# A change to a kernel

A Trainium2 kernel in Tile for eight cores. Each change is traced through the code before it is run; then its result is given, and at the end why.

## The inputs

From the reference program:

~~~python
kernel_name = 'mk_sandwich_d1_jaxref_r4_4ada02'
~~~

The reference program's inputs, by name, type and shape, before any split over the cores:

~~~text
L0_attn_x: bfloat16 [2, 2048, 256]
L0_attn_g: bfloat16 [1]
L0_attn_uv_w: bfloat16 [1152, 256]
L0_attn_gamma: bfloat16 [2, 128]
L0_attn_beta: bfloat16 [2, 128]
L0_attn_w_rel: bfloat16 [511]
L0_attn_o_w: bfloat16 [256, 512]
L0_attn_res_scale: bfloat16 [256]
L0_ffn_gate_weight: bfloat16 [32, 256]
L0_ffn_e_score_correction_bias: bfloat16 [32]
L0_ffn_experts_gate_up: bfloat16 [32, 256, 256]
L0_ffn_experts_down: bfloat16 [32, 256, 128]
L0_ffn_shared_gate_w: bfloat16 [256, 256]
L0_ffn_shared_up_w: bfloat16 [256, 256]
L0_ffn_shared_down_w: bfloat16 [256, 256]
~~~

## The kernel

This version passes the check below.

~~~python
import numpy as np
import ml_dtypes
from contextlib import ExitStack
from concourse import mybir, bass, masks
from concourse.libnrt import PhysicalAddress, get_dma_mask_from_physical, logical_to_physical_core_id
BF = mybir.dt.bfloat16
F = mybir.dt.float32
AF = mybir.ActivationFunctionType
OP = mybir.AluOpType
AX = mybir.AxisListType
L, D, E, S, NE, I, T = 2048, 256, 512, 128, 32, 128, 512
P = 128
NEG = -1e30
CT = ((0,), (1,), (2,), (3,))
CN = (128, 128, 128, 128)
def input_shard_spec():
    return {"L0_attn_x": ("core_a", ("core_b", "hbm"), None)}
def _rope_table():
    half = S // 2
    freq = (10000.0 ** (np.arange(half) / half)).astype(np.float32)
    pos = np.arange(L, dtype=np.float32)
    ang = (pos[:, None] * freq[None]).astype(np.float32).astype(np.float64)
    c, s = np.cos(ang), np.sin(ang)
    t = np.concatenate([c, s, -s], 1).reshape(4, 4, P, 192)
    tab = np.ascontiguousarray(t.transpose(0, 2, 1, 3)).reshape(4, P, 768)
    flat = np.ascontiguousarray(np.concatenate([c, s], 1).reshape(4, 512, 128).transpose(0, 2, 1))
    return tab.astype(ml_dtypes.bfloat16), flat.astype(ml_dtypes.bfloat16)
def _targets(arm):
    me = arm.logical % 4
    out = []
    for d in range(1, 4):
        dst = logical_to_physical_core_id(arm.logical - me + (me ^ d), arm.node_id_4, trn_type="TRN2")
        mask = get_dma_mask_from_physical(arm.pa.phys, dst)
        assert mask == 0xFFFF and dst // 8 == arm.pa.phys // 8
        out.append((dst, mask))
    return out
def kernel(tc, ins, outs):
    nc = tc.nc
    tab, flat = _rope_table()
    cs_d = nc.inline_tensor(tab, name="ropetab")
    cst_d = nc.inline_tensor(flat, name="ropeflat")
    flag_d = nc.inline_tensor(np.repeat(np.array([[0.0], [0.0], [0.0], [1.0]] * 2, dtype=np.float32), P, 1), name="qflag")
    rev_d = nc.dram_tensor("wext", [1024], BF)
    comb_d = [nc.dram_tensor("combd%d" % i, [NE, n], BF) for i, n in enumerate(CN)]
    xb = ins["L0_attn_x"][0]
    uvw = ins["L0_attn_uv_w"]
    def bcast1(ap, n):
        return ap.rearrange("(o a) -> o a", o=1).to_broadcast([P, n])
    with ExitStack() as es:
        cst = es.enter_context(tc.tile_pool(name="cst", bufs=1))
        work = es.enter_context(tc.tile_pool(name="work", bufs=2))
        work3 = es.enter_context(tc.tile_pool(name="work3", bufs=4))
        psA = es.enter_context(tc.tile_pool(name="psA", bufs=4, space=bass.MemoryType.PSUM))
        psB = es.enter_context(tc.tile_pool(name="psB", bufs=2, space=bass.MemoryType.PSUM))
        psC = es.enter_context(tc.tile_pool(name="psC", bufs=2, space=bass.MemoryType.PSUM))
        def bankA(dt=F):
            return psA.tile([P, 512 if dt == F else 1024], dt, name="bankA", tag="bankA")
        def bankB(dt=F):
            return psB.tile([P, 512 if dt == F else 1024], dt, name="bankB", tag="bankB")
        def bankC(dt=F):
            return psC.tile([P, 512 if dt == F else 1024], dt, name="bankC", tag="bankC")
        uvT = cst.tile([P, 2, 1152], BF, name="uvT")
        xo = cst.tile([P, 4, D], BF, name="xo")
        csq = cst.tile([P, 4, 192], BF, name="csq")
        csT = cst.tile([P, 512], BF, name="csT")
        ident = cst.tile([P, P], BF, name="ident")
        gb = cst.tile([P, 2, 2, S], BF, name="gb")
        gsc = cst.tile([P, 1], BF, name="gsc")
        w510 = cst.tile([P, 1], BF, name="w510")
        flg = cst.tile([P, 1], F, name="flg")
        rsc = cst.tile([P, D], BF, name="rsc")
        ebias = cst.tile([P, NE], BF, name="ebias")
        Tb = cst.tile([P, 896], BF, name="Tb")
        w4 = cst.tile([P, 4], BF, name="w4")
        xv = xb.rearrange("(t p) h -> p t h", p=P)
        nc.sync.dma_start(out=xo[:, 0:2, :], in_=xv[:, 0:2, :])
        nc.scalar.dma_start(out=xo[:, 2:4, :], in_=xv[:, 2:4, :])
        nc.sync.dma_start_transpose(out=uvT[:], in_=uvw[:, :])
        nc.gpsimd.dma_start(out=gsc[:], in_=bcast1(ins["L0_attn_g"][:], 1))
        nc.gpsimd.dma_start(out=gb[:, 0], in_=ins["L0_attn_gamma"][:, :].rearrange("(o a) s -> o a s", o=1).to_broadcast([P, 2, S]))
        nc.gpsimd.dma_start(out=gb[:, 1], in_=ins["L0_attn_beta"][:, :].rearrange("(o a) s -> o a s", o=1).to_broadcast([P, 2, S]))
        pid = nc.scalar.partition_id()
        quarter = nc.scalar.snap(pid % 4)
        nc.scalar.dma_start(out=csq[:], in_=cs_d[bass.ds(quarter, 1), :, :].rearrange("o p (t s) -> p (o t) s", t=4))
        nc.scalar.dma_start(out=csT[:], in_=cst_d[bass.ds(quarter, 1), :, :].rearrange("o p t -> p (o t)"))
        nc.scalar.dma_start(out=w510[:], in_=bcast1(ins["L0_attn_w_rel"][510:511], 1))
        nc.scalar.dma_start(out=flg[:], in_=flag_d[bass.ds(pid, 1), :].rearrange("o p -> p o"))
        owT = cst.tile([P, 4, D], BF, name="owT")
        gtT = cst.tile([P, 2, NE], BF, name="gtT")
        sgT = cst.tile([P, 2, 256], BF, name="sgT")
        suT = cst.tile([P, 2, 256], BF, name="suT")
        sdT = cst.tile([P, 2, 256], BF, name="sdT")
        guT = cst.tile([P, 2, 8192], BF, name="guT")
        dnT = cst.tile([P, 8192], BF, name="dnT")
        def late_loads():
            guf = ins["L0_ffn_experts_gate_up"][:, :, :].rearrange("e i h -> (e i) h")
            dnf = ins["L0_ffn_experts_down"][:, :, :].rearrange("e h i -> (e h) i")
            def gu(c):
                r = slice(c * 2048, (c + 1) * 2048)
                nc.sync.dma_start_transpose(out=guT[:, :, r], in_=guf[r, :])
            def dn(c):
                r = slice(c * 2048, (c + 1) * 2048)
                nc.sync.dma_start_transpose(out=dnT[:, r].rearrange("p (o f) -> p o f", o=1), in_=dnf[r, :])
            nc.sync.dma_start_transpose(out=owT[:], in_=ins["L0_attn_o_w"][:, :])
            nc.sync.dma_start_transpose(out=gtT[:], in_=ins["L0_ffn_gate_weight"][:, :])
            gu(0)
            nc.sync.dma_start_transpose(out=sgT[:], in_=ins["L0_ffn_shared_gate_w"][:, :])
            nc.sync.dma_start_transpose(out=suT[:], in_=ins["L0_ffn_shared_up_w"][:, :])
            gu(1)
            gu(2)
            nc.sync.dma_start_transpose(out=sdT[:], in_=ins["L0_ffn_shared_down_w"][:, :])
            gu(3)
            for c in range(4):
                dn(c)
        mhalf = cst.tile([P, 8], F, name="mhalf")
        ones = cst.tile([P, P], BF, name="ones")
        nc.vector.memset(ones[:], 1.0)
        isq = float(1.0 / np.sqrt(np.float32(S)))
        bk = cst.tile([P, 1], F, name="bk")
        wf = cst.tile([P, 1], F, name="wf")
        cnt = [0]
        def small(n):
            cnt[0] += 1
            return cst.tile([P, n], F, name="sm%d" % cnt[0])
        def stats(srcs):
            n = len(srcs)
            cnt[0] += 1
            mv = cst.tile([P, n, 2], F, name="mv%d" % cnt[0])
            st = work.tile([P, n, 6], F, name="bnst%d" % n)
            for k, s in enumerate(srcs):
                nc.vector.bn_stats(st[:, k, :], s)
            for k in range(n):
                nc.vector.bn_aggr(mv[:, k, :], st[:, k, :])
            return mv
        def rms_scale(var, n):
            a, b, r = small(n), small(n), small(n)
            nc.vector.tensor_scalar(a[:], var, scalar1=1e-5, scalar2=1e-10, op0=OP.add, op1=OP.mult)
            nc.vector.tensor_tensor(a[:], a[:], var, op=OP.max)
            nc.gpsimd.tensor_tensor(b[:], a[:], mhalf[:, 0:n], op=OP.pow)
            nc.vector.tensor_scalar(r[:], b[:], scalar1=gsc[:, 0:1], scalar2=None, op0=OP.mult)
            return r
        def ln_scale(var, n):
            a, r = small(n), small(n)
            nc.vector.tensor_scalar(a[:], var, scalar1=1e-5, scalar2=None, op0=OP.add)
            nc.gpsimd.tensor_tensor(r[:], a[:], mhalf[:, 0:n], op=OP.pow)
            return r
        def shift(mv, r, n):
            b = small(n)
            nc.vector.scalar_tensor_tensor(b[:], mv[:, :, 0], -1.0, r[:], op0=OP.mult, op1=OP.mult)
            return b
        def normed(out, src, r, b, k):
            nc.scalar.activation(out, src, AF.Identity, scale=r[:, k:k + 1], bias=b[:, k:k + 1])
        tabs = {}
        Bd = cst.tile([P, 2, 2, 64], BF, name="Bd")
        def rope_table(a):
            g_ = gb[:, 0, a:a + 1, :].to_broadcast([P, 4, S])
            gc, gs = (cst.tile([P, 4, S], BF, name="rope%s%d" % (x, a)) for x in "cs")
            nc.vector.tensor_tensor(gc[:].rearrange("p t (o s) -> p t o s", o=2), g_.rearrange("p t (o s) -> p t o s", o=2),
                                    csq[:, :, 0:64].rearrange("p t (o s) -> p t o s", o=1).to_broadcast([P, 4, 2, 64]), op=OP.mult)
            nc.vector.tensor_tensor(gs[:], g_, csq[:, :, 64:192], op=OP.mult)
            tabs[a] = gc, gs
        def beta_table():
            b4 = gb[:, 1].rearrange("p a (o s) -> p a o s", o=2)
            lo, hi = slice(0, 64), slice(64, 128)
            one = ident[lo, lo].rearrange("p (x o s) -> p x o s", x=1, o=1).to_broadcast([64, 2, 2, 64])
            nc.vector.tensor_tensor(Bd[lo], b4[lo], one, op=OP.mult)
            two = ident[hi, hi].rearrange("p (x s) -> p x s", x=1).to_broadcast([64, 2, 64])
            nc.vector.scalar_tensor_tensor(Bd[hi, :, 0, :], b4[hi, :, 1, :], -1.0, two, op0=OP.mult, op1=OP.mult)
            nc.vector.tensor_tensor(Bd[hi, :, 1, :], b4[hi, :, 0, :], two, op=OP.mult)
        def rope_mul(a, m):
            r = []
            for k, x in enumerate(tabs[a]):
                r.append(cst.tile([P, 4, S], BF, name="roped%d%d" % (a, k)))
                o, i, j = (y.rearrange("p t (o s) -> p t o s", o=2) for y in (r[k][:], m, x[:]))
                nc.vector.tensor_tensor(o[:, :, ::-1, :] if k else o, i, j, op=OP.mult)
            return r
        def rope_beta(a):
            acc = bankA()
            nc.tensor.matmul(acc[:], Bd[:, a].rearrange("p o s -> p (o s)"), csT[:], start=True, stop=False, skip_group_check=True)
            return acc
        def rope_sum(acc, r):
            for t in range(4):
                o = acc[:, t * P:(t + 1) * P]
                nc.tensor.matmul(o, r[0][:, t, :], ident[:], start=False, stop=False, skip_group_check=True)
            for t in range(4):
                o = acc[:, t * P:(t + 1) * P]
                nc.tensor.matmul(o, r[1][:, t, :], ident[:], start=False, stop=(t == 3), skip_group_check=True)
        kown = cst.tile([P, 512], BF, name="kown")
        krem = [cst.tile([P, 512], BF, name="krem%d" % d) for d in range(3)]
        vrem = [cst.tile([P, 4, 512], BF, name="vrem%d" % d, tag="vrem%d" % d) for d in range(3)]
        vown = cst.tile([P, 4, 512], BF, name="vown")
        xc = cst.tile([P, 4, D], BF, name="xc")
        xcT = cst.tile([P, 4, 2, P], BF, name="xcT")
        rsd = cst.tile([P, 4, P], BF, name="rsd")
        xnoT = cst.tile([P, 2, T], BF, name="xnoT")
        qT = cst.tile([P, T], BF, name="qT")
        uT = cst.tile([P, 4, T], BF, name="uT")
        mvo = cst.tile([P, 4, 2], F, name="mvo")
        class Own:
            def __init__(self, t0, n):
                self.t0, self.n, self.pv = t0, n, {}
            def centred(self):
                st = work.tile([P, self.n, 6], F, name="bno%d" % self.n)
                self.pt = [bankA(BF), bankA(BF)]
                for t in range(self.n):
                    nc.vector.bn_stats(st[:, t, :], xo[:, t, :])
                for t in range(self.n):
                    nc.vector.bn_aggr(mvo[:, t, :], st[:, t, :])
            def shifted(self, t):
                nc.vector.tensor_scalar(xc[:, t, :], xo[:, t, :], scalar1=mvo[:, t, 0:1], scalar2=None, op0=OP.subtract)
                for h in range(2):
                    nc.tensor.transpose(self.pt[t // 2][:, (2 * (t % 2) + h) * P:(2 * (t % 2) + h + 1) * P], xc[:, t, h * P:(h + 1) * P], ident)
            def lift(self, t, eng):
                (eng.copy if eng is nc.scalar else eng.tensor_copy)(xcT[:, t:t + 2, :, :].rearrange("p t h c -> p (t h c)"), self.pt[t // 2][:, 0:512])
            def scale(self):
                n = self.n
                mv = mvo[:, self.t0:self.t0 + n, :]
                a, b, r = small(n), small(n), small(n)
                self.r = r
                def last():
                    nc.vector.tensor_tensor(a[:], a[:], mv[:, :, 1], op=OP.max)
                    nc.gpsimd.tensor_tensor(b[:], a[:], mhalf[:, 0:n], op=OP.pow)
                    nc.gpsimd.tensor_scalar(r[:], b[:], scalar1=gsc[:, 0:1], scalar2=None, op0=OP.mult)
                nc.vector.tensor_scalar(a[:], mv[:, :, 1], scalar1=1e-10, scalar2=1e-15, op0=OP.mult, op1=OP.add)
                last()
            def flipx(self):
                for t in range(4):
                    nc.vector.tensor_scalar(rsd[:, t, :], ident[:], scalar1=self.r[:, t:t + 1], scalar2=None, op0=OP.mult)
                self.fx = [bankA(), bankB()]
                for h in range(2):
                    for t in range(4):
                        nc.tensor.matmul(self.fx[h][:, t * P:(t + 1) * P], xc[:, t, h * P:(h + 1) * P], rsd[:, t, :], start=True, stop=True)
            def liftx(self):
                nc.scalar.copy(xnoT[:, 0, :], self.fx[0][:])
                nc.vector.tensor_copy(xnoT[:, 1, :], self.fx[1][:])
            def base(self):
                pq = bankA()
                n = self.n
                for k in range(n):
                    for h in range(2):
                        nc.tensor.matmul(pq[:, k * P:(k + 1) * P], xcT[:, k, h, :], uvT[:, h, 1024:1152], start=(h == 0), stop=(h == 1))
                self.b = cst.tile([P, n, S], BF, name="base")
                for k in range(n):
                    nc.scalar.activation(self.b[:, k, :], pq[:, k * P:(k + 1) * P], AF.Silu, scale=self.r[:, k:k + 1])
            def vmul(self, t):
                pv = self.pv[t] = (bankB, bankB, bankC, bankA)[t]()
                for h in range(2):
                    nc.tensor.matmul(pv[:], xcT[:, t, h, :], uvT[:, h, 512:1024], start=(h == 0), stop=(h == 1))
            def vact(self, t):
                nc.scalar.activation(vown[:, t, :], self.pv[t][:], AF.Silu, scale=self.r[:, t:t + 1])
            def u(self, e):
                pu = bankB()
                for h in range(2):
                    nc.tensor.matmul(pu[:], uvT[:, h, e * P:(e + 1) * P], xnoT[:, h, :], start=(h == 0), stop=(h == 1))
                nc.scalar.activation(uT[:, e, :], pu[:], AF.Silu)
        xlr = cst.tile([P, 4, D], F, name="xlr")
        def residual(t0, n):
            lro = ln_scale(mvo[:, t0:t0 + n, 1], n)
            for k in range(n):
                t = t0 + k
                nc.gpsimd.tensor_scalar(xlr[:, t, :], xo[:, t, :], scalar1=mvo[:, t, 0:1], scalar2=lro[:, k:k + 1], op0=OP.subtract, op1=OP.mult)
                nc.gpsimd.tensor_tensor(xlr[:, t, :], xlr[:, t, :], rsc[:], op=OP.mult)
        class Attn:
            def __init__(self, ck):
                self.ck, self.n, self.i0 = ck, CN[ck], CT[ck][0] * P
                self.g = 512 // self.n
                self.units = (0, 1, 2, 3)
                self.av = None
                self.K = {}
            def scores(self, u):
                n, i0 = self.n, self.i0
                ps = bankC()
                b = self.units[u]
                for k in range(4):
                    o = ps[:, k * n:(k + 1) * n]
                    kk = krem[b - 1][:, k * P:(k + 1) * P] if b else kown[:, k * P:(k + 1) * P]
                    nc.tensor.matmul(o, kk, qT[:, i0:i0 + n], start=True, stop=(b != 3))
                    if b == 3:
                        hi = 511 - i0 + k * P
                        lo = hi - n
                        nc.tensor.matmul(o, ident[:], Td[:, hi:(lo if lo >= 0 else None):-1], start=False, stop=True)
                r = work3.tile([P, 512], BF, name="rr")
                nc.scalar.activation(r[:], ps[:], AF.Relu, scale=isq, bias=bk[:, 0:1])
                K = work3.tile([P, 512], BF, name="KK")
                nc.vector.tensor_tensor(K[:], r[:], r[:], op=OP.mult)
                self.K[u] = K
            def values(self, u):
                n = self.n
                if self.av is None:
                    self.av = [bankA() for _ in range(n // P)]
                s = self.units[u]
                for k in range(4):
                    vv = vrem[s - 1][:, k, :] if s else vown[:, k, :]
                    first = u == 0 and k == 0
                    last = u == len(self.units) - 1 and k == self.g - 1
                    for e in range(4):
                        b, o = (e * n) // 512, (e * n) % 512
                        nc.tensor.matmul(self.av[b][:, o:o + n], vv[:, e * P:(e + 1) * P], self.K[u][:, k * n:(k + 1) * n],
                                         start=(first and o == 0), stop=(last and o + n == 512), skip_group_check=True)
            def finish(self):
                n, i0 = self.n, self.i0
                uo = cst.tile([P, 4, n], BF, name="uo%d" % self.ck)
                m = 512 // n
                for b in range(len(self.av)):
                    nc.vector.tensor_tensor(uo[:, m * b:m * (b + 1), :], self.av[b][:].rearrange("p (a i) -> p a i", a=m), uT[:, m * b:m * (b + 1), i0:i0 + n], op=OP.mult)
                return uo
        x1 = cst.tile([P, 4, D], F, name="x1")
        late = {}
        gms, mks = [], []
        for ck in range(len(CT)):
            gms.append(cst.tile([P, 12], F, name="gm%d" % ck))
            mks.append(cst.tile([P, NE + 2], F, name="mk%d" % ck))
        ebh = cst.tile([P, NE], F, name="ebh")
        def post(ck, uo, res):
            ts_ = CT[ck]
            t0, nt, n = ts_[0], len(ts_), CN[ck]
            po = bankB()
            for k in range(nt):
                for e in range(4):
                    nc.tensor.matmul(po[:, k * D:(k + 1) * D], uo[:, e, k * P:(k + 1) * P], owT[:, e, :], start=(e == 0), stop=(e == 3))
            yield
            y = work.tile([P, nt, D], F, name="y%d" % nt, tag="y")
            nc.vector.tensor_tensor(y[:], po[:, 0:nt * D].rearrange("p (t h) -> p t h", t=nt), xlr[:, t0:t0 + nt, :], op=OP.add)
            mv = stats([y[:, k, :] for k in range(nt)])
            ry = ln_scale(mv[:, :, 1], nt)
            yield
            z = work.tile([P, nt, D], F, name="z%d" % nt, tag="z")
            by = shift(mv, ry, nt)
            for k in range(nt):
                normed(z[:, k, :], y[:, k, :], ry, by, k)
            nc.gpsimd.tensor_tensor(x1[:, t0:t0 + nt, :], z[:], xo[:, t0:t0 + nt, :], op=OP.add)
            yield
            mv = stats([x1[:, t, :] for t in ts_])
            rz = ln_scale(mv[:, :, 1], nt)
            yield
            bz = shift(mv, rz, nt)
            x2 = work.tile([P, nt, D], F, name="x2%d" % nt, tag="x2")
            xh = work.tile([P, nt, D], BF, name="xh%d" % nt, tag="xh")
            xl = work.tile([P, nt, D], BF, name="xl%d" % nt, tag="xl")
            for k in range(nt):
                for o_ in (xh, x2):
                    normed(o_[:, k, :], x1[:, t0 + k, :], rz, bz, k)
            nc.gpsimd.tensor_tensor(xl[:], x2[:], xh[:], op=OP.subtract)
            xhT = cst.tile([P, 2, n], BF, name="xhT%d" % ck)
            xlT = cst.tile([P, 2, n], BF, name="xlT%d" % ck)
            res["x"] = xhT
            yield
            pt = bankB(BF)
            for q, src in ((0, xh), (1, xl)):
                for h in range(2):
                    for k in range(nt):
                        o = (2 * q + h) * n + k * P
                        nc.tensor.transpose(pt[:, o:o + P], src[:, k, h * P:(h + 1) * P], ident)
            nc.scalar.copy(xhT[:].rearrange("p h t -> p (h t)"), pt[:, 0:2 * n])
            nc.scalar.copy(xlT[:].rearrange("p h t -> p (h t)"), pt[:, 2 * n:4 * n])
            yield
            lg = bankB()
            for k in range(nt):
                m = 0
                for src in (xhT, xlT):
                    for h in range(2):
                        nc.tensor.matmul(lg[:, k * NE:(k + 1) * NE], src[:, h, k * P:(k + 1) * P], gtT[:, h, :], start=(m == 0), stop=(m == 3))
                        m += 1
            th = work.tile([P, NE], F, name="th")
            nc.scalar.activation(th[:], lg[:, 0:NE], AF.Tanh, scale=0.5)
            yield
            sfc = work.tile([P, NE], F, name="sfc")
            nc.vector.scalar_tensor_tensor(sfc[:], th[:], 0.5, ebh[:], op0=OP.mult, op1=OP.add)
            gm, mk = gms[ck], mks[ck]
            sf4 = sfc[:].rearrange("p (g k) -> p g k", k=4)
            nc.vector.tensor_reduce(gm[:, 0:8], sf4, axis=AX.X, op=OP.max)
            g8 = work.tile([P, 8], F, name="g8")
            nc.vector.max(g8[:], gm[:, 0:8])
            nc.vector.memset(g8[:, 4:8], NEG)
            gr = work.tile([P, 12], F, name="gr")
            nc.vector.match_replace(gr[:], g8[:], gm[:], 1e30)
            nc.vector.scalar_tensor_tensor(mk[:, 0:NE].rearrange("p (g k) -> p g k", k=4),
                                           gr[:, 0:8].rearrange("p (g o) -> p g o", o=1).to_broadcast([P, 8, 4]), 1e29, sf4, op0=OP.is_ge, op1=OP.mult)
            yield
            e8 = work.tile([P, 8], F, name="e8")
            nc.vector.max(e8[:], mk[:, 0:NE])
            nc.vector.memset(e8[:, 6:8], NEG)
            er = work.tile([P, NE + 2], F, name="er")
            nc.vector.match_replace(er[:], e8[:], mk[:], 1e30)
            sco = work.tile([P, NE], F, name="sco")
            nc.vector.tensor_scalar(sco[:], th[:], scalar1=0.5, scalar2=0.5, op0=OP.mult, op1=OP.add)
            sm = work.tile([P, 1], F, name="sm")
            nc.vector.scalar_tensor_tensor(er[:, 0:NE], er[:, 0:NE], 1e29, sco[:], op0=OP.is_ge, op1=OP.mult, accum_out=sm[:])
            nc.vector.tensor_scalar(sm[:], sm[:], scalar1=1e-20, scalar2=0.4, op0=OP.add, op1=OP.mult)
            cb = work.tile([P, 1, NE], BF, name="cb")
            nc.vector.reciprocal(sm[:], sm[:])
            nc.vector.tensor_scalar(cb[:, 0, :], er[:, 0:NE], scalar1=sm[:, 0:1], scalar2=None, op0=OP.mult)
            yield
            pc = bankB(BF)
            for k in range(nt):
                nc.tensor.transpose(pc[0:NE, k * P:(k + 1) * P], cb[:, k, :], ident)
            combT = work.tile([NE, n], BF, name="combT%d" % nt, tag="combT")
            nc.vector.tensor_copy(combT[:], pc[0:NE, 0:n])
            nc.sync.dma_start(out=comb_d[ck][:, :], in_=combT[:])
            if ck < 2:
                Cb = cst.tile([P, NE, n], BF, name="Cb%d" % ck)
            else:
                if ck == 2:
                    late["Cb"] = cst.tile([P, 2, NE, n], BF, name="Cb23")
                Cb = late["Cb"][:, ck - 2]
            for c in range(4):
                nc.sync.dma_start(out=Cb[:, c * 8:(c + 1) * 8, :], in_=comb_d[ck][c * 8:(c + 1) * 8, :].rearrange("(o e) t -> o e t", o=1).to_broadcast([P, 8, n]))
            yield
            res["C"] = Cb
            yield
        LAG = 8
        hpool = es.enter_context(tc.tile_pool(name="hpool", bufs=LAG + 2))
        class Moe:
            NU = (NE + 2) // 2
            def __init__(self, ck, res, on_dve, on_pool):
                self.ck, self.res, self.on_dve, self.on_pool = ck, res, on_dve, on_pool
                self.acc = None
                self.h, self.pend = {}, []
            def gateup(self, u):
                x = self.res["x"]
                pg = bankA()
                for which in range(2):
                    for k in range(2):
                        m = u * 2 + k
                        o = which * 256 + k * P
                        for h in range(2):
                            if m < 2:
                                w = (sgT, suT)[which][:, h, m * P:(m + 1) * P]
                            else:
                                w = guT[:, h, (m - 2) * 256 + which * P:(m - 2) * 256 + (which + 1) * P]
                            nc.tensor.matmul(pg[:, o:o + P], w, x[:, h, :], start=(h == 0), stop=(h == 1))
                sg = work3.tile([P, 256], BF, name="sg")
                nc.scalar.activation(sg[:], pg[:, 0:256], AF.Silu)
                hT = self.h[u] = hpool.tile([P, 256], BF, name="hT")
                if u in self.on_pool:
                    up = work3.tile([P, 256], BF, name="up")
                    nc.scalar.copy(up[:], pg[:, 256:512])
                    nc.gpsimd.tensor_tensor(hT[:], up[:], sg[:], op=OP.mult)
                else:
                    nc.vector.tensor_tensor(hT[:], pg[:, 256:512], sg[:], op=OP.mult)
                if u:
                    self.pend.append(u)
            def weigh(self):
                if "C" not in self.res:
                    return
                for u in self.pend:
                    eng = nc.vector if u in self.on_dve else nc.gpsimd
                    eng.tensor_tensor(self.h[u][:], self.h[u][:], self.res["C"][:, 2 * u - 2:2 * u, :].rearrange("p e t -> p (e t)"), op=OP.mult)
                self.pend = []
            def down(self, u):
                assert u not in self.pend
                if self.acc is None:
                    self.acc = bankC()
                for k in range(2):
                    m = u * 2 + k
                    dw = sdT[:, m, :] if m < 2 else dnT[:, (m - 2) * 256:(m - 1) * 256]
                    nc.tensor.matmul(self.acc[:, 0:D], self.h[u][:, k * P:(k + 1) * P], dw, start=(m == 0), stop=(m == NE + 1))
        outf = outs[0][:, :, :].rearrange("b l h -> (b l) h")
        GT = ((0, 1), (2,), (3,))
        yos = [cst.tile([P, len(t), D], BF, name="yo%d" % i) for i, t in enumerate(GT)]
        def tail(ck, acc):
            ts_ = CT[ck]
            t0, nt = ts_[0], len(ts_)
            a3 = acc[:, 0:nt * D].rearrange("p (t h) -> p t h", t=nt)
            mv = stats([a3[:, k, :] for k in range(nt)])
            rf = ln_scale(mv[:, :, 1], nt)
            yield
            z = work.tile([P, nt, D], F, name="z%d" % nt, tag="z")
            for k in range(nt):
                nc.vector.tensor_scalar(z[:, k, :], a3[:, k, :], scalar1=mv[:, k, 0:1], scalar2=rf[:, k:k + 1], op0=OP.subtract, op1=OP.mult)
            yo = yos[max(ck - 1, 0)][:, ck % 2 if ck < 2 else 0, :].rearrange("p (t h) -> p t h", t=1)
            nc.vector.tensor_tensor(yo, z[:], x1[:, t0:t0 + nt, :], op=OP.add)
            yield
        def gather(g):
            yo, nt, t0 = yos[g], len(GT[g]), GT[g][0]
            every = cst.tile([P, 8, nt * D], BF, name="every%d" % g, tag=("every0", "vrem0", "vrem2")[g])
            cuts = 4 if g == 2 else 1
            n = P // cuts
            parts = [slice(c * n, (c + 1) * n) for c in range(cuts)]
            with tc.collective(replica_groups=[list(range(8))], shared_outs=[every[:]], sems=cuts) as cc:
                incs = [cc.remote_dma_broadcast_einops(every[p_], yo[p_].rearrange("p t h -> p (t h)"), remote_sem=sem, repeat="R p f -> S p R f") for sem, p_ in zip(cc.sems, parts)]
                for sem, inc, p_ in zip(cc.sems, incs, parts):
                    cc.wait_inc(sem, inc, acquire=[every[p_]])
            for t in range(nt):
                for c, p_ in enumerate(parts):
                    (nc.scalar if c % 2 else nc.sync).dma_start(out=outf.rearrange("(r q) h -> q r h", r=8)[(t0 + t) * P + c * n:(t0 + t) * P + (c + 1) * n, :, :], in_=every[p_, :, t * D:(t + 1) * D])
        ET = mybir.EngineType
        A = [Attn(i) for i in range(4)]
        Td = cst.tile([P, 896], BF, name="Td")
        FRONT = {ET.PE, ET.Activation, ET.DVE, ET.Pool}
        oo = Own(0, 4)
        with tc.manual_schedule(engines=FRONT | {ET.SP}):
            table = cst.tile([P, 1], BF, name="table")
            nc.scalar.activation(table[:], ones[:, 0:1], AF.Silu)
            G, V = nc.gpsimd, nc.vector
            G.memset(mhalf[:], -0.5)
            masks.make_identity(nc, ident[:])
            nc.sync.dma_start(out=rev_d[0:511], in_=ins["L0_attn_w_rel"][:])
            nc.sync.dma_start(out=rsc[:], in_=bcast1(ins["L0_attn_res_scale"][:], D))
            nc.sync.dma_start(out=ebias[:], in_=bcast1(ins["L0_ffn_e_score_correction_bias"][:], NE))
            warm = bankC()
            def heat(n):
                for _ in range(n):
                    nc.tensor.matmul(warm[:, 0:P], ones[:], ones[:], start=True, stop=True)
            heat(40)
            oo.centred()
            oo.scale()
            G.tensor_copy(w4[:], w510[:, 0:1].to_broadcast([P, 4]))
            G.tensor_scalar(bk[:], w510[:], scalar1=isq, scalar2=None, op0=OP.mult)
            G.tensor_copy(wf[:], w510[:])
            nc.sync.dma_start(out=rev_d[511:1023].rearrange("(p a) -> p a", a=4), in_=w4[:])
            for t in range(4):
                oo.shifted(t)
            oo.lift(0, nc.vector)
            oo.lift(2, nc.vector)
            rope_table(1)
            beta_table()
            oo.base()
            for t in range(4):
                oo.vmul(t)
            oo.vact(0)
            oo.vact(1)
            oo.vact(2)
            kr = rope_mul(1, oo.b[:])
            ka = rope_beta(1)
            rope_sum(ka, kr)
            nc.scalar.copy(kown[:, :], ka[:])
            oo.vact(3)
            rope_table(0)
            qr = rope_mul(0, oo.b[:])
            qa = rope_beta(0)
            rope_sum(qa, qr)
            oo.flipx()
            V.tensor_copy(qT[:], qa[:])
            oo.liftx()
            SQ = [(A[k], u) for k, u in ((0, 0), (1, 0), (0, 1), (1, 1), (0, 2), (0, 3), (1, 2), (1, 3))] + [(a, u) for a in A[2:] for u in range(4)]
            A[0].scores(0)
            A[1].scores(0)
            oo.u(0)
            oo.u(1)
            nc.scalar.dma_start(out=Tb[:], in_=bass.AP(tensor=rev_d, offset=0, ap=[[1, P], [1, 896]]))
            past = cst.tile([1, 1], BF, name="past")
            G.tensor_copy(past[:], uvT[0:1, 0, 0:1])
            group = tc.collective(replica_groups=[list(range(8))], shared_outs=[t[:] for t in krem + vrem], sems=6)
            with group as cc:
                got, passed, sent = cc.sems[0:4], cc.sems[4], cc.sems[5]
                n_passed = cc.remote_sem_update_broadcast(passed).ins.remote_sem_inc()
                for arm in tc.SwitchCoreId([ET.Pool], n=512):
                    to = _targets(arm)
                    n_sent = [0]
                    def send(d, dst, src, slot=None):
                        core, mask = to[d]
                        pa = PhysicalAddress.from_phys(core)
                        cc.remote_dma(dst, src, remote_sem=got[d if slot is None else slot], local_sem=sent, pid=pa.pnc, routing_id=pa.rid, dma_engine_mask=mask)
                        n_sent[0] += 16
                    send(1, vrem[1][:, 0:2, :], vown[:, 0:2, :])
                    send(1, krem[1][:], kown[:, :])
                    send(0, krem[0][:], kown[:, :], 3)
                    send(0, vrem[0][:, 0:2, :], vown[:, 0:2, :])
                    send(1, vrem[1][:, 2:4, :], vown[:, 2:4, :])
                    send(0, vrem[0][:, 2:4, :], vown[:, 2:4, :])
                    cc.wait_inc(got[1], 48, acquire=[krem[1][:], vrem[1][:]], block_collective=True)
                    send(0, vrem[2][:], vrem[1][:], 2)
                    send(0, krem[2][:], krem[1][:], 2)
                cc.wait_inc(got[3], 16, acquire=[krem[0][:]])
                cc.wait_inc(got[0], 32, acquire=[vrem[0][:]])
                cc.wait_inc(got[2], 32, acquire=[krem[2][:], vrem[2][:]])
                cc.wait_inc(sent, n_sent[0], acquire_for_writing=[vown[:], kown[:], vrem[1][:], krem[1][:]])
                cc.wait_inc(passed, n_passed, acquire=[krem[2][:]])
            late_loads()
            residual(0, 2)
            for t_ in gms + mks:
                G.memset(t_[:], NEG)
            G.tensor_scalar(ebh[:], ebias[:], scalar1=0.5, scalar2=None, op0=OP.add)
            A[0].scores(1)
            A[0].values(0)
            V.tensor_scalar(Td[:], Tb[:], scalar1=wf[:, 0:1], scalar2=flg[:, 0:1], op0=OP.subtract, op1=OP.mult)
            oo.u(2)
            oo.u(3)
            A[1].scores(1)
            A[1].values(0)
            residual(2, 2)
        def adv(g, n=1):
            for _ in range(n):
                next(g, None)
        with tc.manual_schedule(engines={ET.PE, ET.Pool}):
            R = [{} for _ in CT]
            G = [None] * 4
            before = {7: [0], 8: [0], 9: [1], 10: [0, 1], 11: [0], 12: [0, 1], 13: [1], 14: [1], 15: [2]}
            after = {7: [0], 8: [0], 9: [1], 10: [1], 11: [0], 12: [0], 13: [1], 14: [1]}
            end = {6: [0], 8: [1], 12: [2]}
            for k in range(2, len(SQ)):
                a, u = SQ[k]
                for p_ in before.get(k, ()):
                    adv(G[p_])
                if k + 2 < len(SQ):
                    SQ[k + 2][0].scores(SQ[k + 2][1])
                for p_ in after.get(k, ()):
                    adv(G[p_])
                a.values(u)
                if u == 3:
                    G[a.ck] = post(a.ck, a.finish(), R[a.ck])
                for p_ in end.get(k, ()):
                    adv(G[p_])
            on_dve = ((), (4, 9, 14), (4, 9, 14, 15, 16), (0, 1, 2, 3, 5, 7, 9, 11, 12, 13, 14, 15, 16))
            moes = [Moe(ck, R[ck], on_dve[ck], ()) for ck in range(4)]
            NU = Moe.NU
            steps = {0: [0], 2: [3, 2], 4: [2], 5: [3], 6: [2, 1], 8: [3], 9: [2], 10: [2], 11: [3], 12: [2], 13: [3], 14: [2], 16: [2], 18: [3], 19: [3], 21: [3], 23: [3], 24: [2], 25: [3], 32: [3]}
            tails, gathers = {}, {48: 0, 64: 1}
            d = 0
            for g in range(4 * NU + LAG):
                if g < 4 * NU:
                    moes[g // NU].gateup(g % NU)
                for p_ in steps.get(g, ()):
                    adv(G[p_])
                for m in moes:
                    m.weigh()
                if g in tails:
                    adv(tails[g])
                if g in gathers:
                    gather(gathers[g])
                while d < 4 * NU and d + max(6, LAG - d // 3) <= g:
                    moes[d // NU].down(d % NU)
                    d += 1
                    if d % NU == 0 and d < 4 * NU:
                        t = tail(d // NU - 1, moes[d // NU - 1].acc)
                        tails[g + 1] = tails[g + 5] = t
            t3 = tail(3, moes[3].acc)
            adv(t3, 3)
            gather(2)
~~~

## The check

Each version is built for the chip and then run in the instruction-level simulator with its race detector on. The run must end, and the outputs must be finite and agree with the reference within bounds. A version can fail by a data race, a semaphore race, a deadlock, NaN or inf, wrong values, a read of memory that it has not written, or a refusal by the build. The simulator fills memory that was never written with NaN and refuses most reads of bytes that still belong to an earlier tile. Tile gives a tile its slot at its first write; tiles of one tag take their slots in the order in which the code first writes them, while other ready work may be reordered; a deadlock over slots is found when the kernel is built. The race detector takes semaphore waits and drains, with what follows from them, as order. Queue order serves between TensorE's matmuls and transposes, except in the row-tile case below; on another engine it does not order a compute instruction's write after an earlier compute instruction's read, whatever the distance. It also counts as data races, when nothing orders them, two engines on one PSUM bank and 32-partition quadrant, reads included; two matmuls from different row tiles of one tiling mode into one bank and quadrant; and two Pool instructions in which different Q7 cores both read or both write the same 16 partitions, the cores being counted from each operand's start partition. A wait on an engine's compute instruction covers its earlier compute instructions. Most reads of SBUF or PSUM bytes last written under another tensor's name are refused, padding included.

## Change 1, to the kernel above

~~~diff
--- before.py
+++ after.py
@@ -140,13 +140,12 @@
             nc.vector.tensor_scalar(r[:], b[:], scalar1=gsc[:, 0:1], scalar2=None, op0=OP.mult)
             return r
         def ln_scale(var, n):
-            a, r = small(n), small(n)
-            nc.vector.tensor_scalar(a[:], var, scalar1=1e-5, scalar2=None, op0=OP.add)
-            nc.gpsimd.tensor_tensor(r[:], a[:], mhalf[:, 0:n], op=OP.pow)
+            r = small(n)
+            nc.gpsimd.tensor_scalar(r[:], var, scalar1=1e-5, scalar2=-0.5, op0=OP.add, op1=OP.pow)
             return r
         def shift(mv, r, n):
             b = small(n)
-            nc.vector.scalar_tensor_tensor(b[:], mv[:, :, 0], -1.0, r[:], op0=OP.mult, op1=OP.mult)
+            nc.gpsimd.scalar_tensor_tensor(b[:], mv[:, :, 0], -1.0, r[:], op0=OP.mult, op1=OP.mult)
             return b
         def normed(out, src, r, b, k):
             nc.scalar.activation(out, src, AF.Identity, scale=r[:, k:k + 1], bias=b[:, k:k + 1])
@@ -219,8 +218,7 @@
                 self.r = r
                 def last():
                     nc.vector.tensor_tensor(a[:], a[:], mv[:, :, 1], op=OP.max)
-                    nc.gpsimd.tensor_tensor(b[:], a[:], mhalf[:, 0:n], op=OP.pow)
-                    nc.gpsimd.tensor_scalar(r[:], b[:], scalar1=gsc[:, 0:1], scalar2=None, op0=OP.mult)
+                    nc.gpsimd.tensor_scalar(r[:], a[:], scalar1=-0.5, scalar2=gsc[:, 0:1], op0=OP.pow, op1=OP.mult)
                 nc.vector.tensor_scalar(a[:], mv[:, :, 1], scalar1=1e-10, scalar2=1e-15, op0=OP.mult, op1=OP.add)
                 last()
             def flipx(self):
@@ -586,9 +584,9 @@
         with tc.manual_schedule(engines={ET.PE, ET.Pool}):
             R = [{} for _ in CT]
             G = [None] * 4
-            before = {7: [0], 8: [0], 9: [1], 10: [0, 1], 11: [0], 12: [0, 1], 13: [1], 14: [1], 15: [2]}
-            after = {7: [0], 8: [0], 9: [1], 10: [1], 11: [0], 12: [0], 13: [1], 14: [1]}
-            end = {6: [0], 8: [1], 12: [2]}
+            before = {7: [0], 8: [0], 9: [1], 10: [1], 12: [0], 14: [1], 15: [2]}
+            after = {7: [0], 8: [0], 9: [1], 10: [1], 12: [0], 13: [0], 14: [0, 1]}
+            end = {6: [0], 8: [1], 12: [2], 15: [0]}
             for k in range(2, len(SQ)):
                 a, u = SQ[k]
                 for p_ in before.get(k, ()):
@@ -605,7 +603,7 @@
             on_dve = ((), (4, 9, 14), (4, 9, 14, 15, 16), (0, 1, 2, 3, 5, 7, 9, 11, 12, 13, 14, 15, 16))
             moes = [Moe(ck, R[ck], on_dve[ck], ()) for ck in range(4)]
             NU = Moe.NU
-            steps = {0: [0], 2: [3, 2], 4: [2], 5: [3], 6: [2, 1], 8: [3], 9: [2], 10: [2], 11: [3], 12: [2], 13: [3], 14: [2], 16: [2], 18: [3], 19: [3], 21: [3], 23: [3], 24: [2], 25: [3], 32: [3]}
+            steps = {0: [1], 1: [1], 2: [3, 2], 4: [2, 1], 5: [3], 6: [0, 2], 8: [3], 12: [2, 1], 13: [2, 3], 14: [2], 15: [3], 16: [2], 18: [2], 19: [3], 20: [3], 22: [3], 24: [3], 25: [2, 3], 33: [3]}
             tails, gathers = {}, {48: 0, 64: 1}
             d = 0
             for g in range(4 * NU + LAG):
~~~

### Trace

1. The diff, hunk by hunk.
   - `ln_scale`: the DVE add into `a` and the Pool `pow` against `mhalf` become one Pool `tensor_scalar` (add, pow). One `small` tile goes. Callers: `residual`, `post`, `tail`.
   - `shift`: `scalar_tensor_tensor` moves from DVE to Pool, on `mv`, `r`, `b`.
   - `Own.scale`: two Pool instructions become one, (`a` pow -0.5) mult `gsc`. `b` is still created but no longer touched.
   - `before`/`after`/`end`: the `post` generators 0 and 1 advance at other trips of the score loop.
   - `steps`: all four generators advance at other trips of the MoE loop. This affects the order of bankB, the `work` tags, `res["x"]` and `res["C"]`.

2. `ln_scale` operands. `var` is `mvo[:, t0:t0+n, 1]` or `mv[:, :, 1]`, both SBUF F tiles from `cst`, and `r` is SBUF F. No PSUM operand reaches Pool; the Trainium skill's PSUM page bars that. In `tail`, `a3` is a bankC accumulator, but only `bn_stats` on DVE reads it, and `mv` is SBUF. The value is (var + 1e-5)^-0.5, as before. The kernel already used `pow` on Pool and Pool `tensor_scalar` with two ops in `residual`, so the combination has no new memory and no new kind of scalar.

3. `shift`. Operands are `mv[:, :, 0]` as [P, n] with step 2, `r` [P, n] and `b` [P, n], all SBUF, start partition 0. The result is -mean*r, unchanged. `r` was written by an earlier Pool instruction; Tile tracks that read after write, and core k reads only its own 16 partitions. `b` is read by ACT in `normed`, a tracked dependency. Is `scalar_tensor_tensor` legal on Pool? The Trainium skill does not say; it gives no prohibition and describes Pool as doing two-input elementwise work. This stays as a residual risk of a build refusal, unsupported by any printed line.

4. `Own.scale`. `a` is completed by the DVE max, then Pool computes a^-0.5 times `gsc`. Immediate `scalar1` and pointer `scalar2` have different dtypes (`gsc` is BF). The skill's scalar-operand page says an immediate is fp32 whatever the other scalar's dtype, though it writes of DVE; the Pool form with a BF `gsc` pointer ran before as `scalar1`. Order of operations matches the old pair. `b` is never written, so by the slot rule it takes no slot, and nothing reads it. `mhalf` now has only its memset and the uncalled `rms_scale`; an unread write is harmless.

5. Stages of `post`: 1 `po`; 2 `y`, `ry`; 3 `z`, `x1`; 4 `rz`; 5 `xh`, `xl`, `res["x"]`; 6 `pt`; 7 `lg`, `th`; 8 groups; 9 `cb`; 10 `pc`, `Cb` loads; 11 `res["C"]`. Generators are created at k = 5, 7, 11, 15 (the last unit of each `Attn` in `SQ`).

6. Counts.
   - G0: end 6 (1), 7 (2, 3), 8 (4, 5), before 12 (6), after 12 (7), after 13 (8), after 14 (9), end 15 (10), step 6 (11).
   - G1: end 8 (1), 9 (2, 3), 10 (4, 5), before 14 (6), after 14 (7), steps 0 (8), 1 (9), 4 (10), 12 (11).
   - G2: end 12 (1), before 15 (2), steps 2, 4, 6, 12, 13, 14, 16, 18, 25 (3 to 11).
   - G3: steps 2, 5, 8, 13, 15, 19, 20, 22, 24, 25, 33 (1 to 11).
   All reach 11, and no generator is advanced while still `None`.

7. Do the MoE units find their inputs? `gateup` of chunk 0 starts at g = 0, after G0's stage 6 at k = 12. Chunk 1 starts at g = 17 (stage 6 at k = 14), chunk 2 at 34 (stage 6 at g = 12), chunk 3 at 51 (g = 19). Each `xhT` is written first.

8. The assertion `u not in pend`. d = 0 goes at g = 8 and is never pending. d = 1 goes at g = 9; `res["C"]` for chunk 0 appears at g = 6 before `weigh` in that trip, so `pend` is empty by then. C1, C2, C3 appear at 12, 25 and 33, before chunks 1, 2, 3 begin. `late["Cb"]` is created by G2 at g = 18, before G3 reads it at 25.

9. `hpool`, 10 slots. `gateup(10)` needs hT 0 released; `down(0)` is queued at g = 8. The lag is unchanged, so no slot wait points forward.

10. bankB, two slots. At k = 12 the order is `pt` of G0, `lg` of G0, then `po` of G2. At k = 14 come `pt` and `lg` of G1 while `po` of G2 waits for stage 2 at before 15. `lg` can take the slot of `pt` once ACT has copied it, and the `po` read is DVE work outside the manual order. At end 15 `pc` of G0 follows. At g = 2 `po` of G3, at g = 4 `pc` of G1, then stage 2 of G3 at g = 5. Never more than `po` plus one short-lived bank is pending.

11. `work` tags, two buffers. `xh`/`xl`: G0 at k = 8 and G1 at k = 10 fill both; they are transposed at 12 and 14; G2 writes at g = 6, read at 12; G3 at 15, read at 19. `th`: G0 k = 12 to 14, G1 k = 14 to g = 1, G2 g = 13 to 16, G3 g = 20 to 24. `cb` and `combT` pass in order. Nothing needs a third slot before an earlier release.

12. Can in-order Pool and PE block each other? At g = 6 Pool does G2's stage 5 first, then `weigh`, which waits for C0's DMA; its source `pc` was queued on PE at end 15, and its DVE chain needs only earlier Pool work. PE `down(1)` at g = 9 waits for that `weigh`. G2's transposes at g = 12 need `xl` from g = 6. G3's `pc` at g = 25 needs `xl` from Pool at g = 15. Every wait points to earlier code; the moved `shift` sits between `ln_scale` and `xl`, with no later producer. No cycle.

13. Weighing. No semaphore, DMA, collective or PSUM access is removed, and arithmetic is the same. The riskiest new access is the Pool `scalar_tensor_tensor` in `shift`; `mv`, `r` and `b` being `cst` SBUF tiles closes the memory question, while instruction legality stays unproven. The reordered generators are closed by the counts in steps 6 to 12. The forecast is a pass, with a build refusal as the main alternative.

Verdict before the run: it passes the check (chance of passing: 80 in 100).

### Result

The version was refused by the build.

~~~text
AssertionError: tensor_scalar on nc.gpsimd: op0=pow and op1=mult must each be one of bypass, add, subtract, mult, max, min, is_equal, is_gt, is_ge, is_le, is_lt, the Pool engine's TENSOR_SCALAR op set (neuron-cc: NCC_IXCG966 "Instruction engine check failed (Pool)"; a bit-vector op pair is a Vector-engine-only form there, NCC_IBIR766). not_equal and the bit-vector ops run on nc.vector.tensor_scalar; divide, pow, mod and abs_max on neither engine's tensor_scalar
~~~

## Trying a fix

The message refuses a Pool `tensor_scalar` with op0=pow and op1=mult: its permitted set has mult but no pow. That pair is the line change 1 wrote into `last()` in `Own.scale`, reached by `oo.scale()` before any other new call. `ln_scale` makes the same slip with op0=add and op1=pow, and would be refused next. The old code raised to -0.5 through Pool `tensor_tensor` against `mhalf`, a form the passing kernel used. A repair must take pow out of both `tensor_scalar` calls. Moving them to DVE would not serve, since the message bars pow there too. The `tensor_tensor` power on Pool keeps the moved epsilon add and `shift` on Pool, and `ln_scale` can work in place in its one tile.

~~~diff
--- before.py
+++ after.py
@@ -142,5 +142,6 @@
         def ln_scale(var, n):
             r = small(n)
-            nc.gpsimd.tensor_scalar(r[:], var, scalar1=1e-5, scalar2=-0.5, op0=OP.add, op1=OP.pow)
+            nc.gpsimd.tensor_scalar(r[:], var, scalar1=1e-5, scalar2=None, op0=OP.add)
+            nc.gpsimd.tensor_tensor(r[:], r[:], mhalf[:, 0:n], op=OP.pow)
             return r
         def shift(mv, r, n):
@@ -219,5 +220,6 @@
                 def last():
                     nc.vector.tensor_tensor(a[:], a[:], mv[:, :, 1], op=OP.max)
-                    nc.gpsimd.tensor_scalar(r[:], a[:], scalar1=-0.5, scalar2=gsc[:, 0:1], op0=OP.pow, op1=OP.mult)
+                    nc.gpsimd.tensor_tensor(b[:], a[:], mhalf[:, 0:n], op=OP.pow)
+                    nc.gpsimd.tensor_scalar(r[:], b[:], scalar1=gsc[:, 0:1], scalar2=None, op0=OP.mult)
                 nc.vector.tensor_scalar(a[:], mv[:, :, 1], scalar1=1e-10, scalar2=1e-15, op0=OP.mult, op1=OP.add)
                 last()
~~~

Both powers return to the accepted `tensor_tensor` form, and each remaining Pool `tensor_scalar` uses only add, subtract or mult. The in-place `r` keeps every Q7 core on its own 16 partitions, and `mhalf` is set earlier by Pool. No space is added beyond the original. The first refusal may have hidden another: `shift` runs `scalar_tensor_tensor` on Pool, which nothing printed proves legal. The reordered generators have not run either, but their slot order looks sound. A pass is somewhat more likely. Chance of passing: 66 in 100.

The patched version was refused by the build.

~~~text
ValueError: I-5266: Engine Pool is invalid for TensorScalarPtr instruction. Must be DVE. A scalar_tensor_tensor runs only on the Vector engine (DVE), and the compiler refuses the program. Use nc.vector.scalar_tensor_tensor
~~~

### A second try, on top of the first

The first fault is gone: no `pow` refusal remains, and another refusal that it hid now shows. The error says that Pool is invalid for TensorScalarPtr, the instruction behind `scalar_tensor_tensor`, which runs only on DVE. Change 1 set it off by moving that call in `shift` from DVE to Pool; `post` calls `shift` twice per chunk. Step 3 of the trace had left this form's legality open. It is the only Pool `scalar_tensor_tensor` printed; the others are on `nc.vector`. A repair must give -mean*r without that form. The DVE line would serve, but would undo the move. A Pool `tensor_tensor` multiply followed by a Pool `tensor_scalar` multiply by -1.0 keeps the work on Pool, in forms that the passing kernel used.

~~~diff
--- before.py
+++ after.py
@@ -147,5 +147,6 @@
         def shift(mv, r, n):
             b = small(n)
-            nc.gpsimd.scalar_tensor_tensor(b[:], mv[:, :, 0], -1.0, r[:], op0=OP.mult, op1=OP.mult)
+            nc.gpsimd.tensor_tensor(b[:], mv[:, :, 0], r[:], op=OP.mult)
+            nc.gpsimd.tensor_scalar(b[:], b[:], scalar1=-1.0, scalar2=None, op0=OP.mult)
             return b
         def normed(out, src, r, b, k):
~~~

Both replacement forms are accepted on Pool, all operands are SBUF tiles starting at partition 0, and negation after the product leaves the value unchanged. `b` is in place, core by core, and takes no further space. The first instruction waits for `mv` and `r` and the second for the first's `b`, all of which come earlier, so Pool gains no forward wait. What remains is the reordered generators: a slot deadlock over bankB or a `work` tag could still show once the build gets past its instruction checks. Chance of passing: 80 in 100.

The patched version passed the check.

The run confirms that both refusals are gone and that the moved `shift`, in two Pool instructions, and the new `post` schedule pass together; no run tested either alone, and the patched version was not run on a chip. The patch cures both faults. It gives up the fusion: `ln_scale`, `Own.scale` and `shift` each take two Pool instructions where change 1 had one. No other printed place needs mending.

## Why change 1 failed

The deciding rule for the first refusal comes from its message: Pool's `tensor_scalar` accepts only a listed op set, and `pow` is on neither engine's `tensor_scalar`. Before change 1 the power was `nc.gpsimd.tensor_tensor(..., mhalf[:, 0:n], op=OP.pow)`, another instruction, and every Pool `tensor_scalar` used only subtract, add or mult.

The second refusal has its own rule, again from the message: the form itself, whatever its ops, belongs to the Vector engine. `shift` uses mult twice, and both are in Pool's list for `tensor_scalar`, so the ops were not the fault. Before change 1 each `scalar_tensor_tensor` stood on `nc.vector`, which kept it clear of this rule.

On a chip. The build refuses this version, so no program exists and nothing reaches a chip.

The trace in hindsight. Step 2 went wrong: "The kernel already used `pow` on Pool and Pool `tensor_scalar` with two ops in `residual`, so the combination has no new memory and no new kind of scalar." It joined two separate facts without checking the op per instruction. The kernel before the change uses `pow` only in `tensor_tensor`, and `residual` uses subtract with mult, so no accepted Pool `tensor_scalar` contained `pow`. The removed lines, a `pow` against a slice of the `mhalf` tile of -0.5, were a hint that the immediate form was unavailable. Step 2 is also wrong that "only `bn_stats` on DVE reads it": in `tail` the DVE line `nc.vector.tensor_scalar(z[:, k, :], a3[:, k, :], ...)` reads `a3` too. Both readers are on DVE, so its finding that no PSUM operand reaches Pool stands.

Step 4 repeated the fault on the very instruction refused first: it tested dtypes, order and operands, never whether `pow` is a `tensor_scalar` op there.

Steps 3 and 13 asked the legality question only of `shift`. The second run bore that doubt out, so the risk deserved more weight in the verdict: the kernel before the change had no Pool `scalar_tensor_tensor` to vouch for the move. The advance counts of steps 5 to 8 recount correctly, and the patched version passed with that schedule.

To carry over. When a change puts an op into a `tensor_scalar`, alone or as one of two, check it against that instruction's own op set on that engine: `pow` is accepted here as a Pool `tensor_tensor` and refused as a `tensor_scalar` on Pool and on DVE alike. When it moves an instruction to Pool, check that the form runs there at all: `scalar_tensor_tensor` does not.
